# A change to a kernel

A Trainium2 kernel in raw Bass. Each change is traced through the code before it is run; then its result is given, and at the end why.

## The kernel

This version passes the check below. Parts that the changes do not touch are left out, as marked.

~~~python
from contextlib import ExitStack
import numpy as np
import concourse.bass as bass
from concourse import mybir
F32 = mybir.dt.float32
F32R = mybir.dt.float32r
ALU = mybir.AluOpType
ACT = mybir.ActivationFunctionType
AX = mybir.AxisListType.X
P = 128
B, TQ, D = 8, 112, 256
TK = 375
TOK = B * TQ
KC = D // P
CR = TK // 3
# ... lines 16 to 20 left out
FM = FF // P
SLOT = P
NTILE = (2 * TOK - E0) // SLOT + E0
H1, DH1 = 16, 16
E1, DH2 = 16, 64
EPS = 1e-5
def positive(v):
    return not isinstance(v, int) or v > 0
def hold(eng, waits_seen):
    eng.sem_inc(waits_seen, 1)
def build(nc, a, out, xs, ys):
    ctx = ExitStack()
    with ctx:
        def sb(name, shape, dt=F32):
            return ctx.enter_context(nc.sbuf_tensor(name, shape, dt))
        def sem(name):
            return ctx.enter_context(nc.semaphore(name))
        ps = ctx.enter_context(nc.psum_tensor("ps", [P, 8, 512], F32))
# ... lines 39 to 46 left out
        mhalf = sb("mhalf", [P, 32])
        phalf = sb("phalf", [P, 32])
        x = sb("x", [TQ, B, D])
        xn = sb("xn", [TQ, B, D])
        xnT = sb("xnT", [P, KC, TOK])
        OT = sb("OT", [P, 4, TOK])
        gate = sb("gate", [P, 4])
        tgate = sb("tgate", [P, 4])
        affine = sb("affine", [P, 4, KC])
        st6 = sb("st6", [TQ, B, 6])
        mv = sb("mv", [TQ, B, 2])
        veps = sb("veps", [TQ, B])
        rstd = sb("rstd", [TQ, B])
# ... lines 60 to 62 left out
        wbuf0 = sb("wbuf0", [P, 2 * FM * D])
        acc = sb("acc", [TQ, B, D])
        rt = sb("rt", [TQ, 11, B * E0])
        rs1 = sb("rs1", [TQ, 8, B])
# ... lines 67 to 73 left out
        before = sb("before", [TQ, TQ])
# ... lines 75 to 82 left out
        sloti = sb("sloti", [TQ, 2 * B], mybir.dt.int32)
        own = sb("own", [1, NTILE, E0])
        ownf = sb("ownf", [1, 2 * NTILE])
        owni = sb("owni", [1, 2 * NTILE], mybir.dt.int32)
# ... lines 87 to 94 stand in the diff
        gates = sb("gates", [P, E1])
        sgate = sb("sgate", [P, E1])
        rw = sb("rw", [TQ, B, E1])
        st6c = sb("st6c", [CR, 3, 6])
        mvc = sb("mvc", [CR, 3, 2])
        vepsc = sb("vepsc", [CR, 3])
        rstdc = sb("rstdc", [CR, 3])
# ... lines 102 to 105 left out
        ARENA = 27648
        arena = sb("arena", [P, ARENA])
        def layout(start, *shapes):
            views, at = [], start
            for shape in shapes:
                n = int(np.prod(shape[1:]))
                names = " ".join("abcd"[:len(shape) - 1])
                v = arena[0:shape[0], at:at + n].rearrange(
                    f"p ({names}) -> p {names}", **dict(zip("abcd", shape[1:])))
                views.append(v)
                at += n
            assert at <= ARENA, at
            return views
        (wq, wkv, wo, cx_0, cx_1, hat_0, hat_1, kvin_0, kvin_1, kaug_0, kaug_1, v_0, v_1, qa_0, qa_1, probs, pT,
         ) = layout(0, [P, KC, H0, P], [P, KC, 1024], [P, 4, D], [CR, 3, D], [CR, 3, D],
                    [CR, 3, D], [CR, 3, D], [P, KC, NKP0], [P, KC, NKP0], [P, H0, NKP0], [P, H0, NKP0],
# ... lines 122 to 134 stand in the diff
        xb = (xb_0, xb_1)
        (wd, wu_0, wu_1, wu_2, wdc_0, wdc_1) = layout(
            0, [P, E0, FM * D], [P, KC, FF], [P, KC, FF], [P, KC, FF], [P, FM, D], [P, FM, D])
# ... lines 138 to 144 stand in the diff
        xg = flat[:, 2048:2816].rearrange("p (k n) -> p k n", k=3)
        xgT = flat[:, 2816:3328].rearrange("p (k c n) -> p k c n", k=2, c=KC)
        s_const, s_x, s_w0, s_small, s_w1, s_wF = (sem(n) for n in (
            "consts_loaded", "x_loaded", "w_l0_loaded", "small_loaded", "w_l1_loaded", "w_l1ffn_loaded"))
        s_cx = [sem("ctx_loaded_even"), sem("ctx_loaded_odd")]
        s_fill = sem("constants_made")
        s_seen = sem("waits_seen")
        s_tanh = sem("gates_tanh")
        s_stat, s_rstd, s_xn = sem("stats_done"), sem("rstd_done"), sem("xn_done")
        s_xt, s_xte = sem("xn_transposed"), sem("xnT_ready")
        s_op = sem("outproj_done")
        s_cst, s_cstat, s_crstd, s_hat, s_lat = (sem(n) for n in (
            "ctx_partial_stats", "ctx_stats", "ctx_rstd", "ctx_normed", "latents_in"))
        s_link_v, s_link_p, s_link_a = sem("vector_chain"), sem("pool_chain"), sem("scalar_chain")
        def ring(tag):
            return {n: sem(f"{tag}_{n}") for n in (
                "t1", "q", "k", "v", "t1e", "qe", "ke", "ve", "s", "max", "exp", "rinv",
                "norm", "pt", "pte", "pv", "ote")}
        L0, L1 = ring("l0"), ring("l1")
        s_qt = sem("l1_q_biased")
        s_rlog = sem("router_logits")
        s_rexp, s_rz = sem("router_exp"), sem("router_z")
        s_route = sem("router_weights")
        s_shw, s_wd = sem("shared_w_loaded"), sem("down_w_loaded")
        s_wu = [sem(f"up_w_loaded_{k}") for k in range(3)]
        s_up, s_gelu, s_down, s_acc = (sem(n) for n in ("sh_up", "sh_gelu", "sh_down", "sh_acc"))
        s_zero, s_mask, s_rank, s_idx, s_own = (sem(n) for n in (
            "slots_cleared", "chosen_mask", "ranks_counted", "slots_known", "tile_owner_known"))
        s_scat = sem("rows_scattered")
        s_xg = [sem(f"slot_rows_loaded_{k}") for k in range(3)]
        s_xgt, s_xgte = sem("slot_rows_transposed"), sem("slot_rowsT_ready")
# ... lines 176 to 181 stand in the diff
            "squares_ready", "gating_products", "gating_norms", "gating_z", "gating_exp", "gating_ready"))
        s_gsum = sem("gating_sums")
        s_sge, s_sgz = sem("gates_exp"), sem("gates_loaded")
        (s_xb, s_m, s_mx, s_qkv, s_qk, s_qkTe, s_sc, s_scm, s_nm, s_ex, s_ri, s_p2, s_p2e, s_o, s_att, s_mixd, s_mt,
         s_mte) = (sem("f_" + n) for n in (
             "xb", "qkv_products", "mix_step", "qkv_ready", "qk_transposed", "qkT_ready", "scores", "masked", "max",
             "exp", "rinv", "p_transposed", "pT_ready", "o", "att", "mixed", "mix_transposed", "mixT_ready"))
        s_mixg = sem("f_group_used")
        s_out, s_y = sem("out_stored"), sem("y_ready")
        block = ctx.enter_context(nc.Block())
        @block.sync
        def _(sp):
            def ctx_load(n, dst, p):
                sp.dma_start(dst[p], a["ctx"][n, :, :].rearrange("(p t) d -> p t d", t=3)).then_inc(s_cx[p], 16)
            sp.dma_start(x[:, :, :], a["x"].rearrange("b q d -> q b d")).then_inc(s_x, 16)
            ctx_load(0, cx, 0)
            sp.dma_start(ident[:, :], a["ident"]).then_inc(s_const, 16)
            sp.dma_start(affine[:, :, :].rearrange("p a c -> p (a c)"), a["affine"]).then_inc(s_const, 16)
            sp.dma_start(qsign[:, :], a["qsign"]).then_inc(s_const, 16)
            sp.dma_start(wq, a["wq"].rearrange("(c p) h m -> p c h m", p=P)).then_inc(s_w0, 16)
            sp.dma_start(cos_t[:, :], a["cos"]).then_inc(s_const, 16)
            sp.dma_start(sin_t[:, :], a["sin"]).then_inc(s_const, 16)
            sp.dma_start(wkv, a["wkv"].rearrange("(c p) n -> p c n", p=P)).then_inc(s_w0, 16)
            ctx_load(1, cx, 1)
            sp.dma_start(wo, a["wo"].rearrange("(c p) n -> p c n", p=P)).then_inc(s_w0, 16)
            small = [
                (gate[:, :], a["gate"].rearrange("(a n) -> a n", a=1).broadcast_to([P, 4])),
                (headmask[:, :], a["headmask"]), (iota[:, :], a["iota"]), (causal[:, :], a["causal"]),
                (gw[:, :, :], a["gate_w"].rearrange("(c p) e -> p c e", p=P)),
                (gbias[:, :], a["rbias"].rearrange("(a n) -> a n", a=1).broadcast_to([P, E0])),
                (upb[:, :], a["upb"]), (before[:, :], a["before"]), (lower[:, :], a["lower"]), (edges[:, :], a["edges"]),
                (firsts[:, :], a["firsts"]),
# ... lines 214 to 220 stand in the diff
            ]
            for dst, src in small:
                sp.dma_start(dst, src).then_inc(s_small, 16)
            assert len(small) == N_SMALL
            sp.dma_start(sw_u, a["sw_up"].rearrange("(c p) n -> p c n", p=P)).then_inc(s_shw, 16)
            sp.dma_start(sw_d, a["sw_down"].rearrange("(m p) n -> p m n", p=P)).then_inc(s_shw, 16)
            for k, name in enumerate(("w1q", "w1k", "w1v", "w1o")):
                sp.dma_start(w1[:, k], a[name].rearrange("(c p) n -> p c n", p=P)).then_inc(s_w1, 16)
            with sp.Fori(0, 3) as i:
                for p in (0, 1):
                    sp.wait_ge(s_hat, i * 2 + p + 1)
                    ctx_load(i * 2 + p + 2, cx, p)
            sp.wait_ge(s_fill, N_FILL)
# ... lines 234 to 236 left out
            sp.wait_ge(s_op, B)
# ... lines 238 to 240 left out
            def e_up_load(i):
                if i >= 3:
                    sp.wait_ge(s_eup, 2 * (i - 3) + 2)
# ... lines 244 to 246 left out
            def e_rows_load(i):
                if i >= 3:
                    sp.wait_ge(s_xgt, i - 2)
                sp.dma_start(xg[:, i % 3, :], xs[i * SLOT:(i + 1) * SLOT, :]).then_inc(s_xg[i % 3], 16)
            sp.wait_ge(s_own, 1)
            e_up_load(0)
            e_up_load(1)
            sp.wait_ge(s_scat, 16 * 2 * B)
            e_rows_load(0)
            e_rows_load(1)
            for i in range(NTILE):
# ... lines 258 to 277 stand in the diff
            sp.wait_ge(s_out, 16 * B)
        @block.gpsimd
        def _(pool):
            pool.memset(ones[:, :], 1.0).then_inc(s_fill, 1)
            pool.memset(mhalf[:, :], -0.5).then_inc(s_fill, 1)
            pool.memset(phalf[:, :], 0.5).then_inc(s_fill, 1)
            pool.memset(kvin_0[:, :, NK0:NKP0], 0.0).then_inc(s_fill, 1)
            pool.memset(kvin_1[:, :, NK0:NKP0], 0.0).then_inc(s_fill, 1)
            pool.memset(probs[:, :, NK0:NKP0], 0.0).then_inc(s_fill, 1)
            pool.memset(wtok[:, :, E0:E0 + 1], 1.0).then_inc(s_fill, 1)
            pool.memset(acc[:, :, :], 0.0).then_inc(s_fill, 1)
            pool.wait_ge(s_fill, N_FILL)
            chain = [0]
            def link(ins):
                chain[0] += 1
                ins.then_inc(s_link_p, 1)
                pool.wait_ge(s_link_p, chain[0])
            def tile_rstd(k):
                pool.wait_ge(s_stat, k + 1)
                link(pool.tensor_scalar(veps[:, :], mv[:, :, 1], EPS, None, ALU.add))
                pool.tensor_tensor(rstd[:, :], veps[:, :], mhalf[0:TQ, 0:B], ALU.pow).then_inc(s_rstd, 1)
            def ctx_norm(n, p, late=False):
                pool.wait_ge(s_cstat, n + 1)
                hold(pool, s_seen)
                pool.tensor_scalar(vepsc[:, :], mvc[:, :, 1], EPS, None, ALU.add).then_inc(s_crstd, 1)
                pool.wait_ge(s_crstd, 2 * n + 1)
                pool.tensor_tensor(rstdc[:, :], vepsc[:, :], mhalf[0:CR, 0:3], ALU.pow).then_inc(s_crstd, 1)
# ... lines 305 to 312 left out
            def latents(n, p):
                if positive(n - 1):
                    pool.wait_ge(L0["v"], (n - 1) * 4)
                pool.tensor_copy(kvin[p][:, :, TK:NK0], xnT[:, :, bass.ds(n * TQ, TQ)]).then_inc(s_lat, 1)
# ... lines 317 to 319 left out
            pool.wait_ge(s_xte, B)
# ... lines 321 to 330 left out
            for k in range(2):
                for b in range(B):
                    pool.indirect_dma_start(
                        out=xs, out_offset=bass.IndirectOffsetOnAxis(ap=sloti[:, k * B + b:k * B + b + 1], axis=0),
                        in_=xn[:, b, :], in_offset=None).then_inc(s_scat, 16)
            pool.wait_ge(s_own, 1)
            for i in range(NTILE):
                if i >= 3:
                    pool.wait_ge(s_egelu, (i - 2) * FM)
                e8 = pool.value_load(owni[0:1, NTILE + i:NTILE + i + 1], min_val=0, max_val=(E0 - 1) * FM)
# ... lines 341 to 357 stand in the diff
                if positive(n - 1):
                    pool.wait_ge(s_m, (n - 1) * 8)
                pool.tensor_copy(xb[p], xnT[:, :, bass.ds(n * TQ, TQ)]).then_inc(s_xb, 1)
            f_rows(0, 0)
            f_rows(1, 1)
            with pool.Fori(0, 3) as i:
# ... lines 364 to 366 left out
        def _(act):
            def xnT_out(k, scale, bias):
                for t in range(B):
                    act.wait_ge(s_xt, k * B + t + 1)
                    for c in range(KC):
                        src = ps[:, t, c * TQ:(c + 1) * TQ]
                        dst = xnT[:, c, t * TQ:(t + 1) * TQ]
                        if scale is None:
                            ins = act.activation(dst, src, ACT.Copy)
                        else:
                            ins = act.activation(dst, src, ACT.Identity, scale=affine[:, scale, c:c + 1],
                                                 bias=affine[:, bias, c:c + 1])
                    ins.then_inc(s_xte, 1)
            act.wait_ge(s_const, 16 * N_CONST)
            def l0_t1(n, p):
                for c in range(KC):
                    act.wait_ge(L0["t1"], n * KC + c + 1)
# ... lines 384 to 387 left out
            def l0_q(n, p):
                for k in range(2):
# ... lines 390 to 392 left out
                    bank = (7, 5)[k]
# ... lines 394 to 442 left out
            act.activation(sgate[:, :], gates[:, :], ACT.Exp, scale=-1.0).then_inc(s_sge, 1)
            xnT_out(1, None, None)
            def sh_gelu(u):
                half, m = u // FM, u % FM
                act.wait_ge(s_up, u + 1)
                if u >= 4:
                    act.wait_ge(s_down, u - 3)
                act.activation(hs[:, u % 4, :], ps[:, u % 2, 0:4 * TQ], ACT.Gelu, bias=upb[:, m:m + 1]).then_inc(s_gelu, 1)
# ... lines 451 to 455 left out
            act.activation(wT[:, 0:4 * TQ], ps[0:E0 + 1, 7, 0:4 * TQ], ACT.Copy).then_inc(s_wte, 1)
            for u in range(FM, 2 * FM):
                sh_gelu(u)
                if u == FM + 2:
                    act.wait_ge(s_wt, 2)
                    act.activation(wT[:, 4 * TQ:], ps[0:E0 + 1, 7, 0:4 * TQ], ACT.Copy).then_inc(s_wte, 1)
            act.wait_ge(s_down, 2 * FM)
            for i in range(NTILE):
                act.wait_ge(s_bt, i + 1)
                if i >= 2:
                    act.wait_ge(s_edown, i - 1)
                for m in range(FM):
                    if m % 4 == 0:
# ... lines 469 to 488 stand in the diff
                if positive(g - 3):
                    act.wait_ge(L1["pt"], g - 3)
                act.activation(probs1[:, h % 4, :], ps[0:TQ, h % 2, 0:TK], ACT.Exp, bias=negmax[0:TQ, h % 2:h % 2 + 1],
                               accum_out=rsum[0:TQ, h % 4:h % 4 + 1]).then_inc(L1["exp"], 1)
            def l1_pt(g, h):
                act.wait_ge(L1["pt"], g + 1)
                if positive(g - 1):
                    act.wait_ge(L1["pv"], g - 1)
# ... lines 497 to 522 stand in the diff
            xnT_out(3, None, None)
            act.wait_ge(s_xte, 4 * B)
            act.activation(xsq, xnT[:, :, :], ACT.Square).then_inc(s_gsq, 1)
# ... lines 526 to 528 left out
            def f_att(n, p, step):
# ... lines 530 to 533 left out
                if step == 2:
                    act.wait_ge(s_nm, n + 1)
                    act.activation(pr2, scm, ACT.Exp, bias=am[:, 0:1], accum_out=am[:, 1:2]).then_inc(s_ex, 1)
                if step == 4:
                    act.wait_ge(s_p2, n + 1)
                    act.activation(pT2, ps[0:TQ, 6, 0:TQ], ACT.Copy).then_inc(s_p2e, 1)
# ... lines 540 to 548 left out
        def _(dve):
            chain = [0]
            def link(ins):
                chain[0] += 1
                ins.then_inc(s_link_v, 1)
                dve.wait_ge(s_link_v, chain[0])
# ... lines 555 to 566 left out
            def tile_stats(src):
                for t in range(B):
                    ins = dve.bn_stats(st6[:, t, :], src[:, t, :])
                link(ins)
                for t in range(B):
                    ins = dve.bn_aggr(mv[:, t, :], st6[:, t, :])
                ins.then_inc(s_stat, 1)
            def tile_norm(k, src, last=True):
                dve.wait_ge(s_rstd, k + 1)
                dve.wait_ge(s_stat, k + 1)
                for t in range(B):
                    ins = dve.tensor_scalar(xn[:, t, :], src[:, t, :], mv[:, t, 0:1], rstd[:, t:t + 1],
                                            ALU.subtract, ALU.mult)
                    if last:
                        ins.then_inc(s_xn, 1)
                if not last:
                    link(ins)
            def residual(k, g, bias):
                dve.wait_ge(s_tanh, 1)
                for t in range(B):
                    dve.wait_ge(s_op, k * B + t + 1)
                    src = ps[0:TQ, t, 0:D]
                    if bias is not None:
                        link(dve.tensor_tensor(xn[:, t, :], src, bias[0:TQ, :], ALU.add))
                        src = xn[:, t, :]
# ... lines 592 to 602 left out
            def l0_k(n, p, m):
# ... lines 604 to 606 left out
                bank = L0_BANK["k", m]
                for half in (0, 1):
                    src = ps[64 * half:64 * half + 64, bank, 0:NK0]
# ... lines 610 to 641 left out
            def bc(v, n):
                return v.unsqueeze(2).broadcast_to([v.shape[0], v.shape[1], n])
# ... lines 644 to 695 left out
            def sh_take(half):
                dve.wait_ge(s_down, (half + 1) * FM)
# ... lines 698 to 701 left out
            def e_rows(i):
                dve.wait_ge(s_xgt, i + 1)
                if i >= 2:
                    dve.wait_ge(s_eup, 2 * (i - 2) + 2)
                dve.tensor_copy(xgT[:, i % 2, :, :].rearrange("p c n -> p (c n)"), ps[:, 6 + i % 2, 0:KC * SLOT])\
                   .then_inc(s_xgte, 1)
            def e_down_w(i):
                if i >= 2:
                    dve.wait_ge(s_edown, i - 1)
                e = dve.value_load(owni[0:1, i:i + 1], min_val=0, max_val=E0 - 1)
                dve.tensor_copy(wdc[i % 2].rearrange("p m n -> p (m n)"),
                                wd[:, bass.ds(e, 1), :].rearrange("p a n -> p (a n)")).then_inc(s_wdc, 1)
            def e_take(i):
                dve.wait_ge(s_edown, i + 1)
                if i >= 2:
                    dve.wait_ge(s_yst[i % 2], 16 * (i // 2))
                dve.tensor_copy(yo[:, i % 2, :], ps[:, 4 + i % 2, 0:D]).then_inc(s_ye, 1)
            sh_take(0)
            dve.wait_ge(s_own, 1)
            dve.wait_ge(s_wd, 16 * E0)
# ... lines 722 to 754 stand in the diff
                    if c == 0 and positive(n - 1):
# ... lines 756 to 793 stand in the diff
            dve.wait_ge(s_sge, 1)
            link(dve.tensor_scalar(sgate[:, :], sgate[:, :], 1.0, None, ALU.add))
            link(dve.reciprocal(gates[:, :], sgate[:, :]))
            dve.wait_ge(s_gpow, 1)
            link(dve.tensor_scalar(n2[:, :], rn2[:, :], 1e-12, None, ALU.max))
            link(dve.reciprocal(rn2[:, :], n2[:, :]))
# ... lines 800 to 816 left out
            dve.tensor_tensor(gv(1), gv(11), bc(gs[:, 5, :], E1), ALU.subtract).then_inc(s_gz, 1)
# ... lines 818 to 824 left out
            def f_mix(n, p, g):
# ... lines 826 to 828 left out
                for o, m in ((0, mix0), (1, mix1)):
                    src = ps[0:TQ, g % 4, o * 192:o * 192 + 192]
# ... lines 831 to 877 left out
        def _(pe):
            def T(dst, src, k):
                return pe.transpose(dst, src, ident[0:k, 0:k])
            def xn_T(k, j):
                for t in range(B):
                    pe.wait_ge(s_xn, j * B + t + 1)
                    for c in range(KC):
                        ins = T(ps[:, t, c * TQ:(c + 1) * TQ], xn[:, t, c * P:(c + 1) * P], TQ)
                    ins.then_inc(s_xt, 1)
# ... lines 887 to 898 left out
            def l0_q(n, p):
                pe.wait_ge(s_lat, n + 1)
                for k in range(2):
                    bank = L0_BANK["q", k]
# ... lines 903 to 908 left out
            def l0_kv(n, p, j):
                pe.wait_ge(L0["t1e"], (n + 1) * KC)
                for kind in ("k", "v"):
                    l0_bank_free(n, kind, j)
                    bank = L0_BANK[kind, j]
# ... lines 914 to 1008 left out
            def sh_down(u):
# ... lines 1010 to 1013 left out
                for t in range(4):
                    dst = ps[0:TQ, 2 + 2 * half + t // 2, (t % 2) * D:(t % 2) * D + D]
                    ins = pe.matmul(dst, hs[:, u % 4, t * TQ:(t + 1) * TQ], sw_d[:, m, :],
                                    start=(m == 0 and t % 2 == 0), stop=False, skip_group_check=True)
                    if m == FM - 1:
                        g = 4 * half + t
                        ins = pe.matmul(dst, wT[:, g * TQ:(g + 1) * TQ], dnb[:, :], start=False, stop=True,
                                        skip_group_check=True)
# ... lines 1022 to 1050 left out
            def e_rows(i):
                pe.wait_ge(s_xg[i % 3], 16 * (i // 3 + 1))
                if i >= 2:
                    pe.wait_ge(s_xgte, i - 1)
                for c in range(KC):
                    ins = T(ps[:, 6 + i % 2, c * SLOT:(c + 1) * SLOT], xg[:, i % 3, c * P:(c + 1) * P], SLOT)
                ins.then_inc(s_xgt, 1)
            def e_up(i):
                pe.wait_ge(s_wu[i % 3], 16 * (i // 3 + 1))
                pe.wait_ge(s_xgte, i + 1)
                for m in range(FM):
# ... lines 1062 to 1067 left out
                    if m % 4 == 3:
                        ins.then_inc(s_eup, 1)
            def e_down(i):
# ... lines 1071 to 1073 left out
                for m in range(FM):
                    pe.wait_ge(s_egelu, i * FM + m + 1)
                    ins = pe.matmul(ps[:, 4 + i % 2, 0:D], he[:, i % 2, m, :], wdc[i % 2][:, m, :], start=(m == 0),
                                    stop=(m == FM - 1))
                ins.then_inc(s_edown, 1)
            pe.wait_ge(s_idx, 1)
            pe.wait_ge(s_wte, 2)
            pe.wait_ge(s_gelu, 2 * FM)
            pe.wait_ge(s_acc, 4)
            e_rows(0)
            for i in range(NTILE):
                if i + 1 < NTILE:
                    e_rows(i + 1)
                e_up(i)
                if i:
                    e_down(i - 1)
            e_down(NTILE - 1)
# ... lines 1091 to 1143 stand in the diff
                if positive(g - 1):
                    pe.wait_ge(L1["pte"], g - 1)
                for j in range(3):
                    ins = T(ps[0:CR, 2 + h % 2, j * TQ:(j + 1) * TQ], probs1[:, h % 4, j * CR:(j + 1) * CR], TQ)
                ins.then_inc(L1["pt"], 1)
# ... lines 1149 to 1156 stand in the diff
                for j in range(3):
                    ins = pe.matmul(ps[r:r + 32, 4, col:col + TQ], vm[p][:, j, h, :], pT1[:, h % 2, j * TQ:(j + 1) * TQ],
                                    start=(j == 0 and h % 2 == 0), stop=(j == 2 and h % 2 == 1), tile_position=(0, r))
                ins.then_inc(L1["pv"], 1)
# ... lines 1161 to 1192 stand in the diff
            l1_pt(8 * H1 - 1, 15)
            l1_pv(8 * H1 - 1, 15, 7, 1)
            pe.wait_ge(L1["ote"], B)
            out_proj(w1[:, 3], OT, KC)
            xn_T(3, 3)
            pe.wait_ge(s_xte, 4 * B)
# ... lines 1199 to 1209 left out
            pe.wait_ge(s_wF, 32)
# ... lines 1211 to 1222 left out
            def f_att(n, p, step):
# ... lines 1224 to 1233 left out
                if step == 4:
                    pe.wait_ge(s_ex, n + 1)
                    T(ps[0:TQ, 6, 0:TQ], pr2, TQ).then_inc(s_p2, 1)
                if step == 5:
                    pe.wait_ge(s_p2e, n + 1)
                    pe.matmul(ps[0:TQ, 7, 0:DH2], pT2, qkv[:, p, 128:192], start=True, stop=True).then_inc(s_o, 1)
# ... lines 1240 to 1256 left out
            for g in range(8):
                f_att(7, 1, g)
            pe.wait_ge(s_mte, B)
# ... lines 1260 to 1266 stand in the diff
L0_PREV = {job: (L0_ORDER[j - 3][0] + "e", L0_ORDER[j - 3][1] + 1, int(j < 3)) for j, job in enumerate(L0_ORDER)}
L0_PER = {"t1e": 2, "qe": 2, "ke": 4, "ve": 4}
def constants():
    c = {"ident": np.eye(P, dtype=np.float32)}
    inv = (1.0 / np.float32(10000.0) ** (np.arange(0, DH0, 2, dtype=np.float32) / np.float32(DH0))).astype(np.float32)
    pos = (3 * np.arange(CR)[None, :] + np.arange(3)[:, None]).reshape(-1).astype(np.float32)
# ... lines 1273 to 1286 left out
def kernel(**inputs):
# ... lines 1288 to 1290 left out
    def chunks(v):
        return v.reshape(KC, P).T
    wq = i["L0_xattn_Wq"].reshape(D, H0, DH0)
    arrays = {
        "x": i["x"], "ctx": i["ctx_1024"], "gate": np.concatenate([i["g_xattn"], i["g_ffn"]]),
        "wq": np.concatenate([wq, wq[:, :, 32:], wq[:, :, :32]], axis=2),
        "wkv": i["L0_xattn_Wkv"], "wo": i["L0_xattn_Wo"],
        "affine": np.concatenate([chunks(i["L0_xattn_" + n]) for n in ("gamma_x", "beta_x", "gamma_l", "beta_l")], 1),
        "gate_w": i["L0_ffn_gate_w"], "rbias": i["L0_ffn_bias"], "up_w": i["L0_ffn_up_w"],
        "down_w": i["L0_ffn_down_w"], "down_b": i["L0_ffn_down_b"], "sw_up": i["L0_ffn_sw_up"],
# ... lines 1301 to 1308 stand in the diff
    arrays.update(constants())
    arrays = {k: np.ascontiguousarray(v) for k, v in arrays.items()}
    nc = bacc.Bacc("TRN2", target_bir_lowering=False, num_devices=1)
    aps = {k: nc.dram_tensor("in_" + k, v.shape, mybir.dt.from_np(v.dtype), kind="ExternalInput").ap()
           for k, v in arrays.items()}
    out = nc.dram_tensor("out", (B, TQ, D), F32, kind="ExternalOutput").ap()
# ... lines 1315 to 1319 left out
~~~

## The check

Each version is built for the chip and then run in the instruction-level simulator with its race detector on. The run must end, and the outputs must be finite and agree with the reference within bounds. A version can fail by a data race, a semaphore race, a deadlock, NaN or inf, wrong values, a read of memory that it has not written, or a refusal by the build. The simulator fills memory that was never written with NaN and refuses most reads of bytes that still belong to an earlier tile.

## Change 1, to the kernel above

~~~diff
--- before.py
+++ after.py
@@ -87,8 +87,7 @@
         bt = sb("bt", [P, 3, FM])
         yo = sb("yo", [SLOT, 2, D])
         w1 = sb("w1", [P, 4, KC, D])
-        b1 = sb("b1", [P, 2, KC])
-        bv = sb("bv", [P, D])
+        b1 = sb("b1", [P, 3, KC])
         bo = sb("bo", [P, D])
         simm = sb("simm", [P, KC, E1])
         simsq = sb("simsq", [P, KC, E1])
@@ -122,13 +121,15 @@
                     [KP0, 4, 512], [KP0, 4, 512], [P, H0, TQ], [P, H0, TQ], [TQ, 4, NKP0], [KP0, 4, 4 * TQ])
         cx, hat, kvin, kaug = (cx_0, cx_1), (hat_0, hat_1), (kvin_0, kvin_1), (kaug_0, kaug_1)
         v0, qaug = (v_0, v_1), (qa_0, qa_1)
-        (cy_0, cy_1, ctxT_0, ctxT_1, kT_0, kT_1, vm_0, vm_1, qt, qm_0, qm_1, probs1, pT1,
-         ) = layout(0, [CR, 3, D], [CR, 3, D], [P, KC, TK], [P, KC, TK], [P, KC, TK], [P, KC, TK],
-                    [CR, 3, H1, 32], [CR, 3, H1, 32], [P, KC, TQ], [P, H1, TQ], [P, H1, TQ],
-                    [TQ, 4, TK], [CR, 2, 3 * TQ])
-        cy, ctxT, kT = (cy_0, cy_1), (ctxT_0, ctxT_1), (kT_0, kT_1)
+        (kT, vc, vm_0, vm_1, qt, qm_0, qm_1, probs1, pT1,
+         ) = layout(0, [P, B, KC, TK], [CR, B, 3, D], [CR, 3, H1, 32], [CR, 3, H1, 32], [P, KC, TQ], [P, H1, TQ],
+                    [P, H1, TQ], [TQ, 4, TK], [CR, 2, 3 * TQ])
         vm, qm = (vm_0, vm_1), (qm_0, qm_1)
-        (wqkv, wo1) = layout(ARENA - 6144 - 2048, [P, KC, E1, 3 * DH2], [P, E1 * DH2 // P, D])
+        NEAR = 5
+        near = wbuf0[:, 0:NEAR * KC * TK].rearrange("p (b c k) -> p b c k", b=NEAR, c=KC)
+        (far,) = layout(19024, [P, B - NEAR, KC, TK])
+        (wqkv,) = layout(ARENA - 6144, [P, KC, E1, 3 * DH2])
+        wo1 = wbuf0[:, 0:2048].rearrange("p (k n) -> p k n", k=E1 * DH2 // P)
         (mixT, xsq, xb_0, xb_1, qkv, mix0, mix1, qkT, scm, pr2, pT2, att, mixed, g1,
          ) = layout(0, [P, 8, TOK], [P, KC, TOK], [P, KC, TQ], [P, KC, TQ], [TQ, 2, 192], [TQ, 192], [TQ, 192],
                     [DH2, 2, TQ], [TQ, TQ], [TQ, TQ], [TQ, TQ], [TQ, DH2], [TQ, E1, DH2], [TQ, 16, B * E1])
@@ -138,7 +139,7 @@
         wu, wdc = (wu_0, wu_1, wu_2), (wdc_0, wdc_1)
         sw_u = wbuf0[:, 0:FM * D].rearrange("p (c n) -> p c n", c=KC)
         sw_d = wbuf0[:, FM * D:2 * FM * D].rearrange("p (m n) -> p m n", m=FM)
-        got = wbuf0[0:TQ, :].rearrange("p (k n) -> p k n", k=2 * B)
+        (got,) = layout(ARENA - 6144, [TQ, 2 * B, D])
         flat = OT[:, :, :].rearrange("p c q -> p (c q)")
         hs = flat[:, 0:16 * TQ].rearrange("p (k n) -> p k n", k=4)
         he = flat[:, 0:2048].rearrange("p (k m n) -> p k m n", k=2, m=FM)
@@ -176,6 +177,9 @@
         s_bt, s_wdc = sem("tile_bias_ready"), sem("tile_down_w_ready")
         s_eup, s_egelu, s_edown, s_ye = (sem(n) for n in ("e_up", "e_gelu", "e_down", "e_y_ready"))
         s_yst = [sem("y_stored_even"), sem("y_stored_odd")]
+        s_mstat, s_mrstd, s_mnorm = sem("moe_pair_stats"), sem("moe_pair_rstd"), sem("rows_combined")
+        s_near, s_far, s_kv, s_kve, s_vm = (sem(n) for n in (
+            "ctxT_near_loaded", "ctxT_far_loaded", "kv_products", "kv_ready", "values_spread"))
         s_got = [sem(f"y_gathered_{b}") for b in range(B)]
         s_wt, s_wte = sem("wT_done"), sem("wT_ready")
         s_gsq, s_gmm, s_gpow, s_gz, s_gexp, s_grw = (sem(n) for n in (
@@ -214,7 +218,6 @@
                 (dnb[0:E0, :], a["down_b"]),
                 (dnb[E0:E0 + 1, :], a["sb_down"].rearrange("(a n) -> a n", a=1)),
                 (b1[:, :, :].rearrange("p a c -> p (a c)"), a["bqk"]),
-                (bv[:, :], a["bv"].rearrange("(a n) -> a n", a=1).broadcast_to([P, D])),
                 (bo[:, :], a["bo"].rearrange("(a n) -> a n", a=1).broadcast_to([P, D])),
                 (simm[:, :, :], a["sim"].rearrange("(c p) e -> p c e", p=P)),
                 (gates[:, :], a["gates"].rearrange("(a n) -> a n", a=1).broadcast_to([P, E1])),
@@ -258,20 +261,22 @@
                 if i + 2 < NTILE:
                     e_up_load(i + 2)
                     e_rows_load(i + 2)
+                if 3 <= i < 3 + NEAR:
+                    if i == 3:
+                        sp.wait_ge(s_down, 2 * FM)
+                    sp.dma_start(near[:, i - 3], a["ctxT"][i - 3, :, :].rearrange("(c p) k -> p c k", p=P))\
+                      .then_inc(s_near, 16)
                 if i:
                     sp.wait_ge(s_ye, i)
                     sp.dma_start(ys[(i - 1) * SLOT:i * SLOT, :], yo[:, (i - 1) % 2, :]).then_inc(s_yst[(i - 1) % 2], 16)
             sp.wait_ge(s_ye, NTILE)
             sp.dma_start(ys[(NTILE - 1) * SLOT:, :], yo[:, (NTILE - 1) % 2, :]).then_inc(s_yst[(NTILE - 1) % 2], 16)
-            sp.wait_ge(s_edown, NTILE)
-            ctx_load(0, cy, 0)
-            ctx_load(1, cy, 1)
+            sp.wait_ge(s_eup, 2 * NTILE)
+            sp.dma_start(far, a["ctxT"][NEAR:, :, :].rearrange("b (c p) k -> p b c k", p=P)).then_inc(s_far, 16)
+            sp.wait_ge(s_kve, 4 * NEAR)
+            sp.dma_start(wo1, a["o_proj"].rearrange("(k p) n -> p k n", p=P)).then_inc(s_wF, 16)
+            sp.wait_ge(s_mnorm, B)
             sp.dma_start(wqkv, a["wqkv"].rearrange("(c p) e n -> p c e n", p=P)).then_inc(s_wF, 16)
-            sp.dma_start(wo1, a["o_proj"].rearrange("(k p) n -> p k n", p=P)).then_inc(s_wF, 16)
-            with sp.Fori(0, 3) as i:
-                for p in (0, 1):
-                    sp.wait_ge(L1["t1"], (i * 2 + p + 1) * KC)
-                    ctx_load(i * 2 + p + 2, cy, p)
             for t in range(B):
                 sp.wait_ge(s_y, t + 1)
                 sp.dma_start(out[t, :, :], x[:, t, :]).then_inc(s_out, 16)
@@ -341,17 +346,39 @@
                 pool.tensor_copy(bt[:, i % 3, :], upb[:, bass.ds(e8 + FM, FM)]).then_inc(s_bt, 1)
             pool.wait_ge(s_yst[0], 16 * ((NTILE + 1) // 2))
             pool.wait_ge(s_yst[1], 16 * (NTILE // 2))
-            pool.wait_ge(s_down, 2 * FM)
+            def pair_rstd(k):
+                pool.wait_ge(s_mstat, k + 1)
+                link(pool.tensor_scalar(veps[:, 2 * k:2 * k + 2], mv[:, 2 * k:2 * k + 2, 1], EPS, None, ALU.add))
+                pool.tensor_tensor(rstd[:, 2 * k:2 * k + 2], veps[:, 2 * k:2 * k + 2], mhalf[0:TQ, 0:2], ALU.pow)\
+                    .then_inc(s_mrstd, 1)
+            pool.wait_ge(s_edown, NTILE)
             for b in range(B):
                 for k in range(2):
                     pool.indirect_dma_start(
                         out=got[:, 2 * b + k, :], out_offset=None, in_=ys,
                         in_offset=bass.IndirectOffsetOnAxis(ap=sloti[:, k * B + b:k * B + b + 1], axis=0))\
                         .then_inc(s_got[b], 16)
+                if b in (4, 6):
+                    pair_rstd(b // 2 - 2)
+            pool.memset(vm_0[:, :, :, :], 0.0).then_inc(s_fill, 1)
+            pair_rstd(2)
+            pool.memset(vm_1[:, :, :, :], 0.0).then_inc(s_fill, 1)
+            pair_rstd(3)
+            def spread(n):
+                pool.wait_ge(s_kve, 4 * n + 4)
+                if n == 0:
+                    pool.wait_ge(s_fill, N_FILL + 2)
+                if n >= 2:
+                    pool.wait_ge(L1["pv"], (n - 1) * H1)
+                src = vc[:, n].rearrange("p j (g o d) -> p j g o d", o=2, d=DH1)
+                dst = vm[n % 2].rearrange("p j (g o) d -> p j g o d", o=2)
+                for j in range(3):
+                    for o in (0, 1):
+                        ins = pool.tensor_copy(dst[:, j, :, o, 16 * o:16 * o + 16], src[:, j, :, o, :])
+                ins.then_inc(s_vm, 1)
+            for n in range(B):
+                spread(n)
             tile_rstd(3)
-            pool.memset(vm_0[:, :, :, :], 0.0).then_inc(s_fill, 1)
-            pool.memset(vm_1[:, :, :, :], 0.0).then_inc(s_fill, 1)
-            tile_rstd(4)
             pool.wait_ge(s_gsum, 1)
             pool.tensor_tensor(rn2[:, :], n2[:, :], phalf[0:TQ, 0:B + E1], ALU.pow).then_inc(s_gpow, 1)
             def f_rows(n, p):
@@ -469,20 +496,22 @@
                         act.wait_ge(s_eup, 2 * i + m // 4 + 1)
                     act.activation(he[:, i % 2, m, :], ps[:, 2 * (i % 2) + m // 4, (m % 4) * SLOT:(m % 4 + 1) * SLOT],
                                    ACT.Gelu, bias=bt[:, i % 3, m:m + 1]).then_inc(s_egelu, 1)
-            xnT_out(2, None, None)
-            def l1_t1(n, p):
-                for c in range(KC):
-                    act.wait_ge(L1["t1"], n * KC + c + 1)
-                    if c == 0 and positive(n - 1):
-                        act.wait_ge(L1["v"], (n - 1) * 3)
-                    act.activation(ctxT[p][:, c, :], ps[:, 5 + c, 0:TK], ACT.Copy).then_inc(L1["t1e"], 1)
-            def l1_k(n, p):
-                for c in range(KC):
-                    act.wait_ge(L1["k"], n * KC + c + 1)
-                    if c == 0 and positive(n - 1):
-                        act.wait_ge(L1["s"], (n - 1) * H1)
-                    act.activation(kT[p][:, c, :], ps[:, (6, 7)[c], 0:TK], ACT.Identity,
-                                   bias=b1[:, 1, c:c + 1]).then_inc(L1["ke"], 1)
+            def kv_out(n):
+                for k in range(KC):
+                    act.wait_ge(s_kv, 4 * n + k + 1)
+                    act.activation(kT[:, n, k, :], ps[:, k, 0:TK], ACT.Identity, bias=b1[:, 1, k:k + 1]).then_inc(s_kve, 1)
+                act.wait_ge(s_kv, 4 * n + 3)
+                act.activation(vc[:, n, 0:2, :].rearrange("p j d -> p (j d)"), ps[0:CR, 2, :], ACT.Copy).then_inc(s_kve, 1)
+                act.wait_ge(s_kv, 4 * n + 4)
+                act.activation(vc[:, n, 2, :], ps[0:CR, 3, 0:D], ACT.Copy).then_inc(s_kve, 1)
+            def rowsT_out(t):
+                act.wait_ge(s_xt, 2 * B + t + 1)
+                act.activation(xnT[:, :, t * TQ:(t + 1) * TQ], ps[:, 4 + t % 2, 0:KC * TQ].rearrange("p (c q) -> p c q", c=KC),
+                               ACT.Copy).then_inc(s_xte, 1)
+            for n in range(B):
+                kv_out(n)
+                for t in L1_ROWS[n]:
+                    rowsT_out(t)
             def l1_exp(n, h):
                 g = n * H1 + h
                 act.wait_ge(L1["max"], g + 1)
@@ -497,26 +526,19 @@
                 act.activation(pT1[:, h % 2, :], ps[0:CR, 2 + h % 2, 0:3 * TQ], ACT.Copy).then_inc(L1["pte"], 1)
             def l1_ot(n):
                 act.wait_ge(L1["pv"], (n + 1) * H1)
-                act.activation(OT[:, 0:KC, bass.ds(n * TQ, TQ)], ps[:, 4, 0:KC * TQ].rearrange("p (c q) -> p c q", c=KC),
-                               ACT.Copy).then_inc(L1["ote"], 1)
-            def l1_batch(n, p, nxt):
+                for c in range(KC):
+                    ins = act.activation(OT[:, c, n * TQ:(n + 1) * TQ], ps[:, 4, c * TQ:(c + 1) * TQ], ACT.Identity,
+                                         bias=b1[:, 2, c:c + 1])
+                ins.then_inc(L1["ote"], 1)
+            def l1_batch(n):
                 for h in range(H1):
                     l1_exp(n, h)
-                    if nxt and h == 2:
-                        l1_t1(n + 1, 1 - p)
-                    if nxt and h == 6:
-                        l1_k(n + 1, 1 - p)
-                    if h >= 2 or positive(n):
+                    if h >= 2 or n:
                         l1_pt(n * H1 + h - 2, (h - 2) % 16)
-                    if h == 2 and positive(n):
+                    if h == 2 and n:
                         l1_ot(n - 1)
-            l1_t1(0, 0)
-            l1_k(0, 0)
-            l1_batch(0, 0, True)
-            with act.Fori(0, 3) as i:
-                l1_batch(i * 2 + 1, 1, True)
-                l1_batch(i * 2 + 2, 0, True)
-            l1_batch(7, 1, False)
+            for n in range(B):
+                l1_batch(n)
             l1_pt(8 * H1 - 2, 14)
             l1_pt(8 * H1 - 1, 15)
             l1_ot(7)
@@ -722,33 +744,47 @@
             e_down_w(0)
             e_down_w(1)
             sh_take(1)
+            e_rows(0)
             for i in range(NTILE):
-                e_rows(i)
+                if i + 1 < NTILE:
+                    e_rows(i + 1)
                 if i:
                     e_take(i - 1)
                     if i + 1 < NTILE:
                         e_down_w(i + 1)
             e_take(NTILE - 1)
             dve.wait_ge(s_acc, 4)
+            def rows_norm(t):
+                dve.wait_ge(s_mrstd, t // 2 + 1)
+                dve.tensor_scalar(xn[:, t, :], x[:, t, :], mv[:, t, 0:1], rstd[:, t:t + 1], ALU.subtract, ALU.mult)\
+                   .then_inc(s_xn, 1)
             for b in range(B):
                 dve.wait_ge(s_got[b], 32)
                 for k in range(2):
                     link(dve.scalar_tensor_tensor(acc[:, b, :], got[:, 2 * b + k, :], wtop[:, k, b:b + 1], acc[:, b, :],
                                                   ALU.mult, ALU.add))
-            link(dve.tensor_scalar(acc[:, :, :], acc[:, :, :], 0.1, None, ALU.mult))
-            link(dve.tensor_reduce(rs1[:, 0, :], acc[:, :, :], AX, ALU.max, apply_absolute_value=True))
-            link(dve.tensor_scalar(rs1[:, 1, :], rs1[:, 0, :], 1e-6, None, ALU.add))
-            link(dve.reciprocal(rs1[:, 2, :], rs1[:, 1, :]))
-            link(dve.tensor_tensor(acc[:, :, :], acc[:, :, :], bc(rs1[:, 2, :], D), ALU.mult))
-            link(dve.scalar_tensor_tensor(x[:, :, :], acc[:, :, :], tgate[0:TQ, 2:3], x[:, :, :], ALU.mult, ALU.add))
-            tile_stats(x)
-            tile_norm(3, x)
+                link(dve.tensor_reduce(rs1[:, 0, b:b + 1], acc[:, b, :], AX, ALU.max, apply_absolute_value=True))
+                link(dve.tensor_scalar(rs1[:, 1, b:b + 1], rs1[:, 0, b:b + 1], 0.1, 1e-6, ALU.mult, ALU.add))
+                link(dve.reciprocal(rs1[:, 2, b:b + 1], rs1[:, 1, b:b + 1]))
+                link(dve.tensor_scalar(rs1[:, 3, b:b + 1], rs1[:, 2, b:b + 1], 0.1, tgate[0:TQ, 2:3], ALU.mult, ALU.mult))
+                ins = dve.scalar_tensor_tensor(x[:, b, :], acc[:, b, :], rs1[:, 3, b:b + 1], x[:, b, :], ALU.mult, ALU.add)
+                ins.then_inc(s_mnorm, 1)
+                dve.wait_ge(s_mnorm, b + 1)
+                link(dve.bn_stats(st6[:, b, :], x[:, b, :]))
+                ins = dve.bn_aggr(mv[:, b, :], st6[:, b, :])
+                if b % 2:
+                    ins.then_inc(s_mstat, 1)
+                if b >= 3 and b % 2:
+                    rows_norm(b - 3)
+                    rows_norm(b - 2)
+            rows_norm(6)
+            rows_norm(7)
             def l1_q(n, p):
                 for c in range(KC):
                     dve.wait_ge(L1["q"], n * KC + c + 1)
                     if positive(n):
                         dve.wait_ge(L1["qe"], n * KC)
-                    dve.tensor_scalar(qt[:, c, :], ps[:, (7, 5)[c], 0:TQ], b1[:, 0, c:c + 1], 0.25,
+                    dve.tensor_scalar(qt[:, c, :], ps[:, 6 + c, 0:TQ], b1[:, 0, c:c + 1], 0.25,
                                       ALU.add, ALU.mult).then_inc(s_qt, 1)
                 for c in range(KC):
                     dve.wait_ge(s_qt, n * KC + c + 1)
@@ -756,38 +792,20 @@
                         dve.wait_ge(L1["s"], (n - 1) * H1)
                     dve.tensor_tensor(qm[p][:, 8 * c:8 * c + 8, :], bcm(qt[:, c, :], 8), bc(headmask[:, :], TQ),
                                       ALU.mult).then_inc(L1["qe"], 1)
-            def l1_v(n, p, j):
-                dve.wait_ge(L1["v"], n * 3 + j + 1)
-                if j == 0 and positive(n - 1):
-                    dve.wait_ge(L1["pv"], (n - 1) * H1)
-                src = ps[0:CR, (5, 6, 7)[j], 0:D].rearrange("p (g o d) -> p g o d", o=2, d=DH1)
-                bias = bv[0:CR, :].rearrange("p (g o d) -> p g o d", o=2, d=DH1)
-                dst = vm[p][:, j].rearrange("p (g o) d -> p g o d", o=2)
-                for o in (0, 1):
-                    ins = dve.tensor_tensor(dst[:, :, o, 16 * o:16 * o + 16], src[:, :, o, :], bias[:, :, o, :], ALU.add)
-                ins.then_inc(L1["ve"], 1)
             def l1_batch(n, p, nxt):
                 for h in range(H1):
                     softmax_max(L1, n * H1 + h, h, TK)
                     if nxt and h == 4:
                         l1_q(n + 1, 1 - p)
-                    if nxt and h in (8, 10, 12):
-                        l1_v(n + 1, 1 - p, (h - 8) // 2)
-                    if h >= 1 or positive(n):
+                    if h >= 1 or n:
                         softmax_norm(L1, n * H1 + h - 1, (h - 1) % 16, probs1, TK)
-            dve.wait_ge(s_fill, N_FILL + 2)
             l1_q(0, 0)
-            for j in range(3):
-                l1_v(0, 0, j)
-            l1_batch(0, 0, True)
-            with dve.Fori(0, 3) as i:
-                l1_batch(i * 2 + 1, 1, True)
-                l1_batch(i * 2 + 2, 0, True)
-            l1_batch(7, 1, False)
+            for n in range(B):
+                l1_batch(n, n % 2, n + 1 < B)
             softmax_norm(L1, 8 * H1 - 1, 15, probs1, TK)
             residual(1, 1, bo)
             tile_stats(x)
-            tile_norm(4, x)
+            tile_norm(3, x)
             dve.wait_ge(s_gmm, 1)
             link(dve.tensor_copy(n2[:, 0:B], ps[0:TQ, 1, 0:B]))
             dve.tensor_copy(n2[:, B:], ps[0:TQ, 2, 0:E1]).then_inc(s_gsum, 1)
@@ -1091,53 +1109,60 @@
             pe.wait_ge(s_egelu, NTILE * FM)
             pe.wait_ge(s_ye, NTILE)
             pe.wait_ge(s_xgte, NTILE)
-            xn_T(2, 2)
+            def kv(n):
+                src = near[:, n] if n < NEAR else far[:, n - NEAR]
+                if n == 0:
+                    pe.wait_ge(s_near, 16 * NEAR)
+                if n == NEAR:
+                    pe.wait_ge(s_far, 16)
+                for k in range(KC):
+                    if n:
+                        pe.wait_ge(s_kve, 4 * n - 3 + k)
+                    for c in range(KC):
+                        ins = pe.matmul(ps[:, k, 0:TK], w1[:, 1, c, k * P:(k + 1) * P], src[:, c, :],
+                                        start=(c == 0), stop=(c == KC - 1))
+                    ins.then_inc(s_kv, 1)
+                for j in range(3):
+                    if n and j != 1:
+                        pe.wait_ge(s_kve, 4 * n - 1 + j // 2)
+                    for c in range(KC):
+                        ins = pe.matmul(ps[0:CR, 2 + j // 2, (j % 2) * D:(j % 2) * D + D], src[:, c, j * CR:(j + 1) * CR],
+                                        w1[:, 2, c, :], start=(c == 0 and j != 1), stop=(c == KC - 1),
+                                        skip_group_check=True)
+                    if j:
+                        ins.then_inc(s_kv, 1)
+            def rows_T(t):
+                pe.wait_ge(s_xn, 2 * B + t + 1)
+                if t >= 2:
+                    pe.wait_ge(s_xte, 2 * B + t - 1)
+                for c in range(KC):
+                    ins = T(ps[:, 4 + t % 2, c * TQ:(c + 1) * TQ], xn[:, t, c * P:(c + 1) * P], TQ)
+                ins.then_inc(s_xt, 1)
+            def l1_q(n):
+                pe.wait_ge(s_xte, 2 * B + n + 1)
+                for k in range(KC):
+                    if n:
+                        pe.wait_ge(s_qt, (n - 1) * KC + k + 1)
+                    for c in range(KC):
+                        ins = pe.matmul(ps[:, 6 + k, 0:TQ], w1[:, 0, c, k * P:(k + 1) * P],
+                                        xnT[:, c, n * TQ:(n + 1) * TQ], start=(c == 0), stop=(c == KC - 1))
+                    ins.then_inc(L1["q"], 1)
+            pe.wait_ge(s_w1, 64)
+            for n in range(B):
+                kv(n)
+                for t in L1_ROWS[n]:
+                    rows_T(t)
+                if n == B - 2:
+                    l1_q(0)
+            pe.wait_ge(s_kve, 4 * B)
             pe.wait_ge(s_xte, 3 * B)
-            def l1_t1(n, p):
-                pe.wait_ge(s_cx[p], (n // 2 + 5) * 16 if isinstance(n, int) else n * 8 + (8 if p else 16) + 64)
-                if positive(n):
-                    pe.wait_ge(L1["ve"], n * 3)
-                for c in range(KC):
-                    for t in range(3):
-                        ins = T(ps[:, 5 + c, t * CR:(t + 1) * CR], cy[p][:, t, c * P:(c + 1) * P], CR)
-                    ins.then_inc(L1["t1"], 1)
-            def l1_q(n, p):
-                for k in range(KC):
-                    bank = (7, 5)[k]
-                    if k == 0:
-                        if positive(n):
-                            pe.wait_ge(L1["ve"], n * 3)
-                    else:
-                        pe.wait_ge(L1["t1e"], n * KC + 1)
-                    for c in range(KC):
-                        ins = pe.matmul(ps[:, bank, 0:TQ], w1[:, 0, c, k * P:(k + 1) * P],
-                                        xnT[:, c, bass.ds(n * TQ, TQ)], start=(c == 0), stop=(c == KC - 1))
-                    ins.then_inc(L1["q"], 1)
-            def l1_k(n, p):
-                pe.wait_ge(L1["t1e"], (n + 1) * KC)
-                pe.wait_ge(s_qt, n * KC + 1)
-                for k in range(KC):
-                    for c in range(KC):
-                        ins = pe.matmul(ps[:, (6, 7)[k], 0:TK], w1[:, 1, c, k * P:(k + 1) * P], ctxT[p][:, c, :],
-                                        start=(c == 0), stop=(c == KC - 1))
-                    ins.then_inc(L1["k"], 1)
-            def l1_v(n, p, j):
-                if j == 0:
-                    pe.wait_ge(s_qt, (n + 1) * KC)
-                else:
-                    pe.wait_ge(L1["ke"], n * KC + j)
-                for c in range(KC):
-                    ins = pe.matmul(ps[0:CR, (5, 6, 7)[j], 0:D], ctxT[p][:, c, j * CR:(j + 1) * CR], w1[:, 2, c, :],
-                                    start=(c == 0), stop=(c == KC - 1))
-                ins.then_inc(L1["v"], 1)
             def l1_s(n, p, h):
                 g = n * H1 + h
                 if h == 0:
                     pe.wait_ge(L1["qe"], (n + 1) * KC)
-                    pe.wait_ge(L1["ke"], (n + 1) * KC)
                 if positive(g - 1):
                     pe.wait_ge(L1["exp"], g - 1)
-                pe.matmul(ps[0:TQ, h % 2, 0:TK], qm[p][:, h, :], kT[p][:, h // 8, :], start=True, stop=True)\
+                pe.matmul(ps[0:TQ, h % 2, 0:TK], qm[p][:, h, :], kT[:, n, h // 8, :], start=True, stop=True)\
                   .then_inc(L1["s"], 1)
             def l1_pt(g, h):
                 pe.wait_ge(L1["norm"], g + 1)
@@ -1149,8 +1174,8 @@
             def l1_pv(g, h, n, p):
                 pe.wait_ge(L1["pte"], g + 1)
                 if h == 0:
-                    pe.wait_ge(L1["ve"], (n + 1) * 3)
-                    if positive(n):
+                    pe.wait_ge(s_vm, n + 1)
+                    if n:
                         pe.wait_ge(L1["ote"], n)
                 pair = h // 2
                 r, col = 32 * (pair % 4), (pair // 4) * TQ
@@ -1161,32 +1186,16 @@
             def l1_batch(n, p, nxt):
                 for h in range(H1):
                     l1_s(n, p, h)
-                    if nxt:
-                        if h == 2:
-                            l1_t1(n + 1, 1 - p)
-                        if h == 4:
-                            l1_q(n + 1, 1 - p)
-                        if h == 6:
-                            l1_k(n + 1, 1 - p)
-                        if h in (8, 10, 12):
-                            l1_v(n + 1, 1 - p, (h - 8) // 2)
-                    if h >= 2 or positive(n):
+                    if nxt and h == 4:
+                        l1_q(n + 1)
+                    if h >= 2 or n:
                         l1_pt(n * H1 + h - 2, (h - 2) % 16)
                     if h >= 3:
                         l1_pv(n * H1 + h - 3, h - 3, n, p)
-                    elif positive(n):
+                    elif n:
                         l1_pv(n * H1 + h - 3, h + 13, n - 1, 1 - p)
-            pe.wait_ge(s_w1, 64)
-            l1_t1(0, 0)
-            l1_q(0, 0)
-            l1_k(0, 0)
-            for j in range(3):
-                l1_v(0, 0, j)
-            l1_batch(0, 0, True)
-            with pe.Fori(0, 3) as i:
-                l1_batch(i * 2 + 1, 1, True)
-                l1_batch(i * 2 + 2, 0, True)
-            l1_batch(7, 1, False)
+            for n in range(B):
+                l1_batch(n, n % 2, n + 1 < B)
             l1_pv(8 * H1 - 3, 13, 7, 1)
             l1_pt(8 * H1 - 2, 14)
             l1_pv(8 * H1 - 2, 14, 7, 1)
@@ -1260,7 +1269,8 @@
             pe.wait_ge(s_mx, 64)
             pe.wait_ge(s_att, B)
             out_proj(wo1, mixT, 8)
-N_CONST, N_W0, N_SMALL, N_FILL = 5, 3, 18, 8
+N_CONST, N_W0, N_SMALL, N_FILL = 5, 3, 17, 8
+L1_ROWS = ((), (), (0,), (1, 2), (3, 4), (5, 6), (7,), ())
 L0_ORDER = [("t1", 0), ("t1", 1), ("q", 0), ("q", 1), ("k", 0), ("v", 0), ("k", 1), ("v", 1), ("k", 2), ("v", 2),
             ("k", 3), ("v", 3)]
 L0_BANK = {job: 5 + j % 3 for j, job in enumerate(L0_ORDER)}
@@ -1301,8 +1311,8 @@
         "upb": np.concatenate([i["L0_ffn_sb_up"], i["L0_ffn_up_b"].reshape(-1)]).reshape((E0 + 1) * FM, P).T,
         "sw_down": i["L0_ffn_sw_down"], "sb_down": i["L0_ffn_sb_down"],
         "w1q": i["L1_xattn_Wq"].T, "w1k": i["L1_xattn_Wk"].T, "w1v": i["L1_xattn_Wv"].T, "w1o": i["L1_xattn_Wo"].T,
-        "bqk": np.concatenate([chunks(i["L1_xattn_bq"]), chunks(i["L1_xattn_bk"])], 1),
-        "bv": i["L1_xattn_bv"], "bo": i["L1_xattn_bo"], "sim": i["L1_ffn_sim_matrix"], "gates": i["L1_ffn_gates"],
+        "bqk": np.concatenate([chunks(i["L1_xattn_" + n]) for n in ("bq", "bk", "bv")], 1),
+        "ctxT": i["ctx_1024"].transpose(0, 2, 1), "bo": i["L1_xattn_bo"], "sim": i["L1_ffn_sim_matrix"], "gates": i["L1_ffn_gates"],
         "wqkv": np.concatenate([i["L1_ffn_q_proj"], i["L1_ffn_k_proj"], i["L1_ffn_v_proj"]], 2).transpose(1, 0, 2),
         "o_proj": i["L1_ffn_o_proj"].reshape(E1 * DH2, D),
     }
~~~

### Trace

1. Hunks in order, without judgement.
- `b1` grows to three columns; `bv` goes.
- New L1 layout: `kT`, `vc` for all batches. `near`, `wo1` sit in `wbuf0`; `far` is at 19024; `got` and `wqkv` are at ARENA-6144.
- New semaphores `s_mstat`, `s_mrstd`, `s_mnorm`, `s_near`, `s_far`, `s_kv`, `s_kve`, `s_vm`.
- SP: near loads at tiles 3..7, then far, `wo1`, `wqkv`.
- Pool: `pair_rstd`, memsets of `vm`, `spread`.
- ACT: `kv_out`, `rowsT_out`, bias in `l1_ot`, loops unrolled.
- DVE: `e_rows` one ahead, combine per batch, `rows_norm`, no `l1_v`; q banks 6, 7.
- PE: `kv`, `rows_T`, `l1_q`, unrolled batches. Host: `ctxT`, `bqk`, `N_SMALL` 17, `L1_ROWS`.

2. Arena ranges in floats. `kT` 0..6000, `vc` ..12144, `vm_0` ..13680, `vm_1` ..15216, `qt` ..15440, `qm_0` ..17232, `qm_1` ..19024, `probs1` ..20524, `pT1` ..21196. `far` is 3*750: 19024..21274. `got` is 21504..25600, `wqkv` 21504..27648. The MoE layout with FM = 8 and E0 = 8 (the size ARENA admits, FF's line being left out) is `wd` 0..16384, `wu` ..22528, `wdc` ..26624. SBUF use shrinks with `bv`.

3. Does `far` trample live bytes? It covers parts of `wu_1` and `wu_2`; SP holds it with `sp.wait_ge(s_eup, 2 * NTILE)`, so every up product has read them. Later `probs1` and `pT1` lie over it. ACT writes `probs1` only after `L1["max"]`, which follows `l1_s`, and PE passes `pe.wait_ge(s_kve, 4 * B)` first, so `kv(7)` has finished reading `far`. Closed.

4. `near` uses 3750 of 4096 floats of `wbuf0`, which held `sw_u` and `sw_d`. The wait `s_down >= 2*FM` at i = 3 means all shared down matmuls, hence gelus and up matmuls, are over. Could that wait hang? PE completes the shared part before its tile loop (`pe.wait_ge(s_acc, 4)`), so no. Five loads give 80 = `16 * NEAR`. `wo1` overwrites 0..2048 after `s_kve >= 20`, which is `kv(4)` evacuated.

5. `got` lies on `wu_2` and `wdc`; the gather waits `s_edown >= NTILE`, and that implies the up products too. `wqkv` covers `got` after `s_mnorm >= 8`, when each batch's `got` reads are linked. `s_wF` is read only at 32 with two DMAs, so no partial count can satisfy it.

6. DVE `e_rows` one tile ahead. i = 0: `e_rows(1)` needs `s_xgt` 2; PE emits `e_rows(1)` in its first trip with no `s_xgte` wait. i = 1: `e_rows(2)` needs `s_xgt` 3 and `s_eup` 2; PE's `e_rows(2)` needs `s_xgte` 1, present. i = 10: `e_rows(11)` needs `s_eup` 20, up(9) done; PE issued e_up(9) in trip 9 before e_down(8). SP's row load 11 is issued in trip 9 after `s_ye` 8 at most, and DVE has done `e_take(8)`. Last trip skips `e_rows`. `xgT` slot parity is covered by the `s_eup` wait. No cycle.

7. Combine loop. Value: the old form was tgate*0.1*acc/(0.1*max+1e-6); the new one computes 0.1*max+1e-6, its reciprocal, times 0.1 times tgate. Equal. Each dependent pair is linked; `x` is held by `dve.wait_ge(s_mnorm, b + 1)` before `bn_stats`. An immediate beside a `[P,1]` scalar is permitted: the Trainium skill (scalar operands) makes the immediate fp32 regardless of the other scalar's dtype.

8. Cycle between Pool and DVE? `s_mstat` reaches 1 after b = 1, 2 after b = 3. DVE at b = 3 needs `s_mrstd` 1; Pool gives it after issuing gather 4, needing only b = 1. At b = 5 `s_mrstd` 2 comes after gather 6. At b = 7 `s_mrstd` 3 needs `s_mstat` 3 from b = 5. The final `s_mrstd` 4 needs b = 7's `bn_aggr`, issued before rows_norm(4). All progress. Is the even `bn_aggr` covered by the odd one's increment? It is earlier on the strict-FIFO DVE queue, and the odd batch's linked instructions follow it. `s_stat`/`s_rstd` drop one round and `tile_rstd(3)`, `tile_norm(3, x)` match.

9. `kv` banks. n = 0 follows waits on `s_egelu`, `s_ye`, `s_xgte`. For n = 5: k = 0 waits `s_kve` 17, k = 1 waits 18, j = 0 waits 19, j = 2 waits 20; ACT increments in order bank 0, 1, 2, 3. Does j = 1, never started, accumulate stale data? The Trainium skill (PSUM) says a `first_mm` clears the bits over the whole bank on the quadrants written. j = 0 starts with 125 rows, all four quadrants, so j = 1's first product overwrites columns 256..511 and its second adds. `s_kv` rises by 4 per batch, as ACT's 4n+1..4n+4 expect.

10. Rows: `rows_T(t)` waits `s_xn` 16+t+1; t = 2 waits `s_xte` 17, evacuation of t = 0 from bank 4. Both PE and ACT walk `L1_ROWS`, naming 0..7 once. `s_xt` and `s_xte` end at 24, so `xn_T(3, 3)` and `xnT_out(3)` still match. Before `pv` uses bank 4, `s_xte >= 3*B` holds. `l1_q(0)` uses banks 6, 7, read by DVE; later queries wait on the same bank's `s_qt`.

11. `spread`: n = 0 waits both memsets; n = 2 waits `pv` 16, batch 0 complete; n = 7 waits 96, batch 5 complete. Six copies, the last increments; each core takes its own share in order and the writes do not overlap. PE waits `s_vm` n+1. `vc` and `vm` are written over `wd`, whose last DVE read precedes `s_ye` NTILE and `s_edown` NTILE.

12. Maths: natural token order is used in `kT` columns and in `vc` blocks alike, so the softmax sum is unaffected. Probabilities are normalised before transposing, so `bv` added after is exact; OT partition 32*(pair%4), chunk pair//4, equals `chunks(bv)`. `N_SMALL` drops by the one removed load. `qm` reuse waits `s` (n-1)*16. Later `xsq` and `g1` overlay `vc` and `vm` only after all `pv`.

13. Weighing: no fault found. The riskiest access is the `far` buffer shared with `probs1`, closed by `pe.wait_ge(s_kve, 4 * B)`; next is the unstarted j = 1 group, closed by j = 0's start. Remaining doubt sits in lines left out. The forecast is a pass.

Verdict before the run: it passes the check (chance of passing: 87 in 100).

### Result

The version passed the check.

## Why change 1 passed

A near version deadlocked:

~~~text
DeadlockException: Deadlock detected!
simulate(): machine quiescent with 52 timeline(s) still parked — deadlock:
  core 0 I-10008: parked on SemWait { wait: SyncWait { sync_type: semaphore, id: 113, ant_name: Some("xn_done"), wait_mode: sem_ge_imm, wait_value: Some(25), wait_reg: None }, receive_overhead_ns: 29 }
  core 0 I-1211:
~~~

From that version to this one:

~~~diff
--- before.py
+++ after.py
@@ -806,5 +806,5 @@
             residual(1, 1, bo)
             tile_stats(x)
-            tile_norm(4, x)
+            tile_norm(3, x)
             dve.wait_ge(s_gmm, 1)
             link(dve.tensor_copy(n2[:, 0:B], ps[0:TQ, 1, 0:B]))
~~~

The easiest break is the count of layer-norm rounds. The change removes one `tile_stats(x)`, one `tile_norm` and one `tile_rstd`, and moves that round to `s_mstat` and `s_mrstd`. The final round is therefore number 3.

`tile_norm(k, ...)` waits `dve.wait_ge(s_rstd, k + 1)` and `dve.wait_ge(s_stat, k + 1)`. Pool's last round is `tile_rstd(3)`, so `s_rstd` ends at 4. The line that keeps this right is `tile_norm(3, x)`, which waits for 4.

The near version differs only in `tile_norm(4, x)`. It waits for 5 on both semaphores, and nothing printed supplies a fifth increment. DVE stops before its last eight `s_xn` increments, so `s_xn` stays at 24: 16 from the earlier rounds plus 8 from `rows_norm`. PE's `xn_T(3, 3)` then waits for 3 * 8 + 0 + 1 = 25, which is exactly the printed park on `xn_done` with `wait_value: Some(25)`. The printed part of the message names this follow-on wait; DVE's park on `s_rstd` is likely among the 52 timelines.

The rule, from the code, is that a wait needs increments that add up to at least its value. The near version on a chip is not run.

The trace in hindsight. Step 8 decided it, in its closing words "`tile_rstd(3)`, `tile_norm(3, x)` match". That is the count the near version gets wrong, though the step gives it half a line and never works out 4 against 5. Step 10 has the matching total of 24 on the transposes.



Step 2's E0 = 8 was inferred from the arena size, since its line is left out. Step 5's claim that `s_wF` is read only at 32 also rests partly on left-out lines. The pass settles the doubt of step 13 about left-out lines for the simulator check only.

To carry over. When a change moves one numbered round onto other semaphores, recount the later rounds on both sides: where each round adds one increment and round k waits for `k + 1`, the index of the consumer's last round must equal the number of increments its producers still make, less one.
